# A change to a kernel

A Trainium2 kernel in Tile for eight cores. Each change is traced through the code before it is run; then its result is given, and at the end why.

## The kernel

This version passes the check below. Lines that stand in the diff are not repeated here, as marked.

~~~python
import numpy as np
import ml_dtypes
import concourse.bass as bass
from concourse import mybir
F32 = mybir.dt.float32
BF = mybir.dt.bfloat16
F16 = mybir.dt.float16
U16 = mybir.dt.uint16
ALU = mybir.AluOpType
# ... lines 10 to 15 stand in the diff
def input_shard_spec():
    return {"x": (("core_a", "core_b"), None, None, None)}
def _consts():
    p = np.arange(128)
    inv = 1.0 / 10000.0 ** (np.arange(2) / 2.0)
    n = np.arange(64)
    d = p % 8
    pos = np.where(d[:, None] < 4, (n // 8)[None, :], (n % 8)[None, :])
    ang = pos * inv[d % 2][:, None]
    f = np.zeros((128, 0), np.float32)
    cols = {}
    def add(store, name, a):
        cols[name] = (store["w"], a.shape[1])
        store["a"].append(a)
        store["w"] += a.shape[1]
    fs = {"a": [], "w": 0}
    add(fs, "cos", np.cos(ang).astype(np.float32))
    add(fs, "sin", np.sin(ang).astype(np.float32))
    h = (p % 64) // 8
    add(fs, "hmask", (h[:, None] == np.arange(8)[None, :]).astype(np.float32))
    add(fs, "eoff", np.tile(CAP * np.arange(8, dtype=np.float32)[None, :], (128, 1)))
    add(fs, "tie", np.tile(-2e-6 * np.arange(8, dtype=np.float32)[None, :], (128, 1)))
    add(fs, "qmask", (p[:, None] // 16 == np.arange(8)[None, :]).astype(np.float32))
    add(fs, "mhalf", np.full((128, 4), -0.5, np.float32))
    add(fs, "emod", (p[:, None] % 16 == p[None, :] % 16).astype(np.float32))
    add(fs, "identf", np.eye(128, dtype=np.float32))
    bs = {"a": [], "w": 0}
    add(bs, "ident", np.eye(128))
    add(bs, "eye64", (p[:, None] % 64 == np.arange(64)[None, :]) * 1.0)
    add(bs, "bneg", -1.0 * (p[:, None] // 64 == p[None, :] // 64))
    add(bs, "tri", 1.0 * (p[:, None] < p[None, :]))
    add(bs, "ones", np.ones((128, 128)))
    reg = np.where(n // 8 < 4, 0, np.where(n // 8 < 6, 1, 2))
    oh = (np.arange(3)[:, None] == reg[None, :]) * 1.0
    r1 = np.zeros((128, 128))
    r1[:3] = np.tile(oh, (1, 2))
    r2 = np.zeros((128, 512))
    r2[:3] = np.tile(-1e30 * (1 - oh), (1, 8))
    add(bs, "reg1", r1)
    add(bs, "reg2", r2)
    fa = np.concatenate(fs["a"], 1).astype(np.float32)
    ba = np.concatenate(bs["a"], 1).astype(ml_dtypes.bfloat16)
    io = np.tile(np.arange(NE * CAP)[None, :], (128, 1)).astype(np.float16)
    return fa, ba, io, cols
def kernel(tc, ins, outs):
    nc = tc.nc
    out = outs[0]
    fa, ba, io, cols = _consts()
    fa_d = nc.inline_tensor(fa, "const_f32")
    ba_d = nc.inline_tensor(ba, "const_bf16")
    io_d = nc.inline_tensor(io, "const_f16")
# ... lines 67 to 76 stand in the diff
        xf = x[0].rearrange("h w c -> (h w) c").rearrange("(t a p) c -> a p t c", a=2, p=128)
        xa = cst.tile([128, 9, 64], BF, name="xa")
        nc.sync.dma_start(out=xa[:, 6:9, :], in_=xf[bass.ds(hh, 1), :, 6:9, :].squeeze(0))
        nc.sync.dma_start(out=xa[:, 0:6, :], in_=xf[bass.ds(hh, 1), :, 0:6, :].squeeze(0))
        ba_s = cst.tile([128, ba.shape[1]], BF, name="ba_s")
        nc.scalar.dma_start(out=ba_s[:], in_=ba_d[:, :])
        fa_s = cst.tile([128, fa.shape[1]], F32, name="fa_s")
        nc.scalar.dma_start(out=fa_s[:], in_=fa_d[:, :])
        io_s = cst.tile([128, NE * CAP], F16, name="io_s")
        nc.gpsimd.dma_start(out=io_s[:], in_=io_d[:, :])
        def cf(name):
            o, w = cols[name]
            return fa_s[:, o:o + w]
        def cb(name):
            o, w = cols[name]
            return ba_s[:, o:o + w]
        wqkv = cst.tile([65, 192], BF, name="wqkv")
        nc.gpsimd.dma_start(out=wqkv[0:64, :], in_=ins["L0_conv_W_qkv"][:, :])
        nc.gpsimd.dma_start(out=wqkv[64:65, :], in_=ins["L0_conv_b_qkv"].unsqueeze(0) if hasattr(ins["L0_conv_b_qkv"], "unsqueeze") else ins["L0_conv_b_qkv"][:].unsqueeze(0))
        wp = cst.tile([65, 64], BF, name="wp")
        nc.gpsimd.dma_start(out=wp[0:64, :], in_=ins["L0_conv_W_proj"][:, :])
        nc.gpsimd.dma_start(out=wp[64:65, :], in_=ins["L0_conv_b_proj"][:].unsqueeze(0))
        rw = cst.tile([8, 64], BF, name="rw")
        nc.gpsimd.dma_start(out=rw[:], in_=ins["L0_ffn_router_w"][:, :])
        xr2 = x[0].rearrange("(r a) w c -> a r (w c)", a=2)
        xres = cst.tile([128, 3, 3, 64], BF, name="xres")
        for i in CH:
            r0 = 8 * i + 2
            segs = [(0, 8, r0)] if i < 2 else [(0, 6, r0), (6, 8, 0)]
            for (a, b, r) in segs:
# ... lines 107 to 125 stand in the diff
        nc.vector.tensor_scalar(wr4[:, :, 0, :], wv4[:, :, 1, :], -1.0, None, ALU.mult)
        nc.vector.tensor_copy(wr4[:, :, 1, :], wv4[:, :, 0, :])
        rwx = cst.tile([9, 64], F32, name="rwx")
        nc.vector.memset(rwx[:], 1.0 / 64.0)
        rsum = cst.tile([8, 1], F32, name="rsum")
# ... lines 131 to 137 stand in the diff
        rhi = cst.tile([64, 9], BF, name="rhi")
# ... lines 139 to 149 stand in the diff
        mhi = cst.tile([65, 9], BF, name="mhi")
        mlo = cst.tile([65, 9], BF, name="mlo")
        nc.vector.tensor_copy(mhi[:], m2f[:])
        nc.vector.tensor_tensor(mlo[:], m2f[:], mhi[:], ALU.subtract)
        xnT, V2, QKbd, atw = [], [], [], []
        for c in range(3):
            t = cst.tile([65, 384], BF, name=f"xnT{c}")
            nc.gpsimd.memset(t[64:65, :], 1.0)
            xnT.append(t)
            t = cst.tile([128, 3, 8, 2, 9], BF, name=f"V2{c}")
            nc.gpsimd.memset(t[:], 0.0)
            nc.gpsimd.memset(t[0:64, :, :, 0, 8:9], 1.0)
            nc.gpsimd.memset(t[64:128, :, :, 1, 8:9], 1.0)
            V2.append(t)
            t = cst.tile([128, 2, 3, 128], BF, name=f"QKbd{c}")
            nc.gpsimd.memset(t[0:64, :, :, 64:128], 0.0)
            nc.gpsimd.memset(t[64:128, :, :, 0:64], 0.0)
            QKbd.append(t)
            t = cst.tile([65, 384], BF, name=f"atw{c}")
            nc.gpsimd.memset(t[64:65, :], 1.0)
            atw.append(t)
        xg = cst.tile([128, NE, 3, CAP], BF, name="xg")
        yT = cst.tile([128, 3, NE, CAP], BF, name="yT")
        x2a = cst.tile([128, 3, 3, 64], F32, name="x2a")
        Pm = []
        gat = cst.tile([128, 3, 2, 3], F32, name="gat")
# ... lines 176 to 257 stand in the diff
            AW = atw[ci][0:64, :].rearrange("p (s w) -> p s w", s=8)
            for j in range(3):
                src = atp[:, j].rearrange("p g (s u) -> p g s u", s=8)
                for (u0, u1) in ([(0, 8)] if j < 2 else [(0, 6), (6, 8)]):
                    w0 = (16 * j + 4 + 2 * u0) % 48
                    dst = AW[:, :, w0:w0 + 2 * (u1 - u0)].rearrange("p s (u g) -> p g s u", g=2)
                    nc.scalar.copy(dst, src[:, :, :, u0:u1])
# ... lines 265 to 385 stand in the diff
                    nc.scalar.copy(yT[:, c, eb:e + 1, :], yp[:, 0:e + 1 - eb, :])
# ... lines 387 to 397 stand in the diff
                nc.tensor.matmul(pb[:, s, :], lhsT=g[64:128, 128 * s:128 * s + 128], rhs=cb("ident")[64:128, 64:128], start=True, stop=True)
            for s in range(3):
                nc.vector.scalar_tensor_tensor(o1[:, s, :], pa[:, s, :], gat[:, ci, 0, s:s + 1], x2a[:, ci, s, :], ALU.mult, ALU.add)
                nc.vector.scalar_tensor_tensor(ob[:, s, :], pb[:, s, :], gat[:, ci, 1, s:s + 1], o1[:, s, :], ALU.mult, ALU.add)
# ... lines 402 to 408 stand in the diff
        every = [cst.tile([128, 8, 192], BF, name=f"ev{c}") for c in range(3)]
        with tc.collective(replica_groups=[list(range(8))], shared_outs=[e[:] for e in every], sems=3) as cc:
            for c in range(3):
                cc.remote_dma_broadcast_einops(every[c][:], obs[c][:].rearrange("p s c -> p (s c)"), remote_sem=cc.sems[c], repeat="R p f -> S p R f")
            for c in range(3):
                cc.wait_inc(cc.sems[c], 16, acquire=[every[c][:]])
        q = 0
        for c in range(3):
            i = CH[c]
            for r in range(8):
                b, h_ = r // 2, r % 2
                segs = [(0, 8)] if i < 2 else [(0, 6), (6, 8)]
                for (a0, a1) in segs:
                    h0 = (16 * i + 4 + h_ + 2 * a0) % 48
                    dst = out[b, h0:h0 + 2 * (a1 - a0) - 1:2, :, :].rearrange("h w c -> h (w c)").rearrange("h (k d) -> h k d", k=16)
                    eng = (nc.sync, nc.gpsimd, nc.scalar, nc.gpsimd)[q % 4]
                    q += 1
                    eng.dma_start(out=dst, in_=every[c][16 * a0:16 * a1, r, :])
~~~

## The check

Each version is built for the chip and then run in the instruction-level simulator with its race detector on. The run must end, and the outputs must be finite and agree with the reference within bounds. A version can fail by a data race, a semaphore race, a deadlock, NaN or inf, wrong values, a read of memory that it has not written, or a refusal by the build. The simulator fills memory that was never written with NaN and refuses most reads of bytes that still belong to an earlier tile. Tile gives a tile its slot at its first write; tiles of one tag take their slots in the order in which the code first writes them, while other ready work may be reordered; a deadlock over slots is found when the kernel is built.

## Change 1, to the kernel above

~~~diff
--- before.py
+++ after.py
@@ -10,6 +10,7 @@
 ACT = mybir.ActivationFunctionType
 AX = mybir.AxisListType
 CAP = 144
+HT = 114
 NE = 8
 CH = (2, 0, 1)
 SCALE = 8 ** -0.5
@@ -67,10 +68,8 @@
     import contextlib
     with contextlib.ExitStack() as es:
         cst = es.enter_context(tc.sbuf_pool(name="cst", bufs=1))
-        wk = es.enter_context(tc.sbuf_pool(name="wk", bufs=2))
-        ps_s = es.enter_context(tc.psum_pool(name="ps_s", bufs=2))
-        ps_m = es.enter_context(tc.psum_pool(name="ps_m", bufs=2))
-        ps_h = es.enter_context(tc.psum_pool(name="ps_h", bufs=4))
+        wk = es.enter_context(tc.sbuf_pool(name="wk", bufs=1))
+        ps = es.enter_context(tc.psum_pool(name="ps", bufs=1))
         x = ins["x"]
         pid = nc.sync.partition_id()
         hh = pid % 2
@@ -107,19 +106,28 @@
                 nc.sync.dma_start(
                     out=xres[16 * a:16 * b, i].rearrange("p s c -> p (s c)"),
                     in_=xr2[bass.ds(hh, 1), r:r + b - a, :].squeeze(0).rearrange("r (k d) -> r k d", k=16))
-        wi = tc.dram_tile([5456, 128], BF, name="wi")
+        w13 = cst.tile([124, 44, 2, 64], BF, name="w13")
         for k, nm in ((0, "L0_ffn_w1"), (1, "L0_ffn_w3")):
-            nc.gpsimd.dma_start(out=wi[:, 64 * k:64 * k + 64], in_=ins[nm][:, :, :].rearrange("e h c -> (e h) c"))
-        w13T = cst.tile([128, 1, 5456], BF, name="w13T")
-        w2T = cst.tile([128, 6, 1024], BF, name="w2T")
-        w2r = tc.dram_tile([NE, 2, 64, 682], BF, name="w2r")
-        for d in range(2):
-            nc.gpsimd.dma_start(out=w2r[:, d].rearrange("e c h -> e (c h)"), in_=ins["L0_ffn_w2"][:, :, :].rearrange("e c h -> e (c h)"))
-        w2rf = w2r[:].rearrange("e d c h -> (e d c) h")
-        nc.sync.dma_start_transpose(out=w2T[:, 0:5, :], in_=w2rf[:, 0:640])
-        nc.sync.dma_start_transpose(out=w2T[:, 5:6, :], in_=w2rf[:, 554:682])
-        nc.vector.memset(w2T[0:86, 5, :], 0.0)
-        nc.sync.dma_start_transpose(out=w13T[:], in_=wi[:, :])
+            nc.scalar.dma_start(out=w13[:, :, k, :], in_=ins[nm][:, :, :].rearrange("e h c -> (e h) c").rearrange("(p t) c -> p t c", t=44))
+        w2n = cst.tile([128, 4, 684], BF, name="w2n")
+        nc.gpsimd.memset(w2n[:, :, 682:684], 0.0)
+        nc.sync.dma_start(out=w2n[:, :, 0:682], in_=ins["L0_ffn_w2"][:, :, :].rearrange("e c h -> (e c) h").rearrange("(g p) h -> p g h", p=128))
+        w13T = cst.tile([128, 125, 44], BF, name="w13T")
+        nc.gpsimd.memset(w13T[:, 124, :], 0.0)
+        w2T = cst.tile([HT, 4, 6, 2, 2, 64], BF, name="w2T")
+        def prep_w(q):
+            if q < 6:
+                t0, t1 = 8 * q, min(8 * q + 8, 44)
+                tp = ps.tile([128, 8, 128], BF, name="wtp", tag=f"w{q % 2}")
+                for t in range(t0, t1):
+                    nc.tensor.transpose(tp[:, t - t0, 0:124], w13[:, t].rearrange("p a c -> p (a c)"), cb("ident")[0:124, 0:124])
+                nc.scalar.copy(w13T[:, 0:124, t0:t1], tp[:, 0:t1 - t0, 0:124].rearrange("p t q -> p q t"))
+            else:
+                g = q - 6
+                tp = ps.tile([HT, 6, 128], BF, name="w2tp", tag=f"w{q % 2}")
+                for k in range(6):
+                    nc.tensor.transpose(tp[:, k, :], w2n[:, g, HT * k:HT * k + HT], cb("ident"))
+                nc.scalar.copy(w2T[:, g].rearrange("p q e d c -> p (q e) d c"), tp[:].rearrange("p q (e c) -> p (q e) c", e=2).unsqueeze(2).to_broadcast([HT, 12, 2, 64]))
         wr = cst.tile([65, 128], BF, name="wr")
         wv4 = wqkv[:, 0:128].rearrange("p (a b c) -> p a b c", b=2, c=2)
         wr4 = wr[:, :].rearrange("p (a b c) -> p a b c", b=2, c=2)
@@ -131,7 +139,7 @@
         nc.vector.tensor_reduce(rsum[:], rw[:], AX.X, ALU.add)
         nc.vector.tensor_scalar(rsum[:], rsum[:], -1.0 / 64.0, None, ALU.mult)
         nc.vector.tensor_scalar(rwx[0:8, :], rw[:], rsum[:], None, ALU.add)
-        rt_ps = ps_m.tile([64, 9], F32, name="rt_ps", tag="m")
+        rt_ps = ps.tile([64, 9], F32, name="rt_ps", tag="m1")
         nc.tensor.transpose(rt_ps[:], rwx[:], cf("identf")[0:9, 0:9])
         rwT = cst.tile([64, 9], F32, name="rwT")
         nc.vector.tensor_copy(rwT[:], rt_ps[:])
@@ -139,11 +147,11 @@
         rlo = cst.tile([64, 9], BF, name="rlo")
         nc.vector.tensor_copy(rhi[:], rwT[:])
         nc.vector.tensor_tensor(rlo[:], rwT[:], rhi[:], ALU.subtract)
-        wpt_ps = ps_m.tile([64, 66], BF, name="wpt_ps", tag="m")
+        wpt_ps = ps.tile([64, 66], BF, name="wpt_ps", tag="m1")
         nc.tensor.transpose(wpt_ps[:, 0:65], wp[:], cb("ident")[0:65, 0:65])
         wpT = cst.tile([64, 65], F32, name="wpT")
         nc.vector.tensor_copy(wpT[:], wpt_ps[:, 0:65])
-        m2_ps = ps_m.tile([65, 9], F32, name="m2_ps", tag="m")
+        m2_ps = ps.tile([65, 9], F32, name="m2_ps", tag="m1")
         nc.tensor.matmul(m2_ps[:], lhsT=wpT[:], rhs=rwT[:], start=True, stop=True)
         m2f = cst.tile([65, 9], F32, name="m2f")
         nc.vector.tensor_copy(m2f[:], m2_ps[:])
@@ -176,82 +184,81 @@
         wid = cst.tile([128, 3, 24], U16, name="wid")
         mhalf = cf("mhalf")
         def rsqrt(dst, ssq, eps):
-            v = wk.tile([128, 3], F32, name="rsv")
+            v = wk.tile([128, 3], F32, name="rsv", bufs=3)
             nc.vector.tensor_scalar(v[:], ssq, 1.0 / 64.0, eps, ALU.mult, ALU.add)
             nc.gpsimd.tensor_tensor(dst, v[:], mhalf[:, 0:3], ALU.pow)
         def attention(ci):
             i = CH[ci]
             xt = xa[:, 3 * i:3 * i + 3, :]
-            s = wk.tile([128, 3], F32, name="ln_s")
+            s = wk.tile([128, 3], F32, name=f"ln_s{ci}")
             nc.vector.tensor_reduce(s[:], xt, AX.X, ALU.add)
-            xc = wk.tile([128, 3, 64], F32, name="ln_xc")
+            xc = wk.tile([128, 3, 64], F32, name=f"ln_xc{ci}")
             nc.vector.scalar_tensor_tensor(xc[:], s[:].unsqueeze(2).to_broadcast([128, 3, 64]), -1.0 / 64.0, xt, ALU.mult, ALU.add)
-            sq = wk.tile([128, 3, 64], F32, name="ln_sq")
+            sq = wk.tile([128, 3, 64], F32, name=f"ln_sq{ci}")
             nc.scalar.activation(sq[:], xc[:], ACT.Square)
-            ssq = wk.tile([128, 3], F32, name="ln_ssq")
+            ssq = wk.tile([128, 3], F32, name=f"ln_ssq{ci}")
             nc.vector.tensor_reduce(ssq[:], sq[:], AX.X, ALU.add)
-            rs = wk.tile([128, 3], F32, name="ln_rs")
+            rs = wk.tile([128, 3], F32, name=f"ln_rs{ci}")
             rsqrt(rs[:], ssq[:], 1e-6)
-            xn = wk.tile([128, 3, 64], BF, name="xn")
+            xn = wk.tile([128, 3, 64], BF, name=f"xn{ci}")
             nc.vector.tensor_tensor(xn[:], xc[:], rs[:].unsqueeze(2).to_broadcast([128, 3, 64]), ALU.mult)
-            tp = ps_m.tile([64, 384], BF, name="tp", tag="m")
+            tp = ps.tile([64, 384], BF, name="tp", tag=f"m{ci}")
             for j in range(3):
                 nc.tensor.transpose(tp[:, 128 * j:128 * j + 128], xn[:, j, :], cb("ident"))
             XT = xnT[ci]
             nc.scalar.copy(XT[0:64, :], tp[:])
             XT3 = XT[:].rearrange("p (j t) -> p j t", j=3)
-            qk = ps_m.tile([128, 2, 192], F32, name="qk", tag="m")
-            rqk = ps_m.tile([128, 2, 192], F32, name="rqk", tag="m")
-            for (dst, w) in ((qk, wqkv), (rqk, wr)):
+            t1 = wk.tile([128, 6, 64], BF, name=f"rope1{ci}")
+            t2 = wk.tile([128, 6, 64], BF, name=f"rope2{ci}")
+            rot = wk.tile([128, 6, 64], BF, name=f"rot{ci}")
+            for (w, dst, tab, tg) in ((wqkv, t1, "cos", "m"), (wr, t2, "sin", "s")):
+                qk = ps.tile([128, 2, 192], F32, name="qk", tag=f"{tg}{ci}")
                 for a in range(2):
                     for g in range(2):
-                        nc.tensor.matmul(dst[64 * g:64 * g + 64, a, :], lhsT=w[:, 64 * a:64 * a + 64],
+                        nc.tensor.matmul(qk[64 * g:64 * g + 64, a, :], lhsT=w[:, 64 * a:64 * a + 64],
                                          rhs=XT3[:, :, 64 * g:64 * g + 64], start=True, stop=True)
-            t1 = wk.tile([128, 6, 64], BF, name="rope1")
-            t2 = wk.tile([128, 6, 64], BF, name="rope2")
-            rot = wk.tile([128, 6, 64], BF, name="rot")
-            nc.vector.tensor_tensor(t1[:], qk[:].rearrange("p a (j n) -> p (a j) n", j=3), cf("cos").unsqueeze(1).to_broadcast([128, 6, 64]), ALU.mult)
-            nc.vector.tensor_tensor(t2[:], rqk[:].rearrange("p a (j n) -> p (a j) n", j=3), cf("sin").unsqueeze(1).to_broadcast([128, 6, 64]), ALU.mult)
+                nc.vector.tensor_tensor(dst[:], qk[:].rearrange("p a (j n) -> p (a j) n", j=3), cf(tab).unsqueeze(1).to_broadcast([128, 6, 64]), ALU.mult)
             nc.vector.tensor_tensor(rot[:], t1[:], t2[:], ALU.add)
             bd = QKbd[ci]
             for g in range(2):
                 nc.gpsimd.tensor_copy(bd[64 * g:64 * g + 64, :, :, 64 * g:64 * g + 64].rearrange("p a j n -> p (a j) n"), rot[64 * g:64 * g + 64])
-            ex = wk.tile([128, 6, 8, 64], BF, name="qkex")
+            ex = wk.tile([128, 6, 8, 64], BF, name=f"qkex{ci}")
             hm = cf("hmask")
             for h in range(8):
                 nc.vector.tensor_scalar(ex[:, :, h, :], rot[:], hm[:, h:h + 1], None, ALU.mult)
-            vp = ps_m.tile([128, 3, 64], F32, name="vp", tag="m")
+            vp = ps.tile([128, 3, 64], F32, name="vp", tag=f"m{ci}")
             for j in range(3):
                 nc.tensor.matmul(vp[:, j, :], lhsT=XT[:, 128 * j:128 * j + 128], rhs=wqkv[:, 128:192], start=True, stop=True)
             v2 = V2[ci]
             for g in range(2):
                 nc.scalar.copy(v2[64 * g:64 * g + 64, :, :, g, 0:8], vp[64 * g:64 * g + 64].rearrange("p j (h d) -> p j h d", h=8))
-            pv = ps_m.tile([64, 3, 8, 2, 9], F32, name="pv", tag="m")
-            at = wk.tile([64, 3, 2, 8, 8], BF, name="at")
+            pv = ps.tile([64, 3, 8, 2, 9], F32, name="pv", tag=f"m{ci}")
+            at = wk.tile([64, 3, 2, 8, 8], BF, name=f"at{ci}")
             msk = (i == 2)
             for j in range(3):
-                S = ps_s.tile([128, 8, 64], F32, name="S", tag="s")
+                S = ps.tile([128, 8, 64], F32, name="S", tag=f"s{ci}")
                 nc.tensor.matmul(S[:].rearrange("p h n -> p (h n)"), lhsT=bd[:, 0, j, :], rhs=ex[:, 3 + j].rearrange("p h n -> p (h n)"), start=True, stop=not msk)
                 if msk:
                     nc.tensor.matmul(S[:].rearrange("p h n -> p (h n)"), lhsT=cb("reg1")[0:3, :], rhs=cb("reg2")[0:3, :], start=False, stop=True)
-                mx = wk.tile([128, 8], BF, name="mx")
+                mx = wk.tile([128, 8], BF, name=f"mx{ci}")
                 nc.vector.tensor_reduce(mx[:], S[:], AX.X, ALU.max)
-                dg = wk.tile([128, 8, 64], BF, name="dg")
+                dg = wk.tile([128, 8, 64], BF, name=f"dg{ci}")
                 nc.gpsimd.tensor_tensor(dg[:], cb("eye64").unsqueeze(1).to_broadcast([128, 8, 64]), mx[:].unsqueeze(2).to_broadcast([128, 8, 64]), ALU.mult)
-                ST = ps_s.tile([128, 8, 64], F32, name="ST", tag="s")
+                ST = ps.tile([128, 8, 64], F32, name="ST", tag=f"s{ci}")
                 STf = ST[:].rearrange("p h n -> p (h n)")
                 nc.tensor.matmul(STf, lhsT=bd[:, 1, j, :], rhs=ex[:, j].rearrange("p h n -> p (h n)"), start=True, stop=False)
                 if msk:
                     nc.tensor.matmul(STf, lhsT=cb("reg1")[0:3, :], rhs=cb("reg2")[0:3, :], start=False, stop=False)
                 nc.tensor.matmul(STf, lhsT=cb("bneg"), rhs=dg[:].rearrange("p h n -> p (h n)"), start=False, stop=True)
-                PT = wk.tile([128, 8, 64], BF, name="PT")
+                PT = wk.tile([128, 8, 64], BF, name=f"PT{ci}")
                 nc.scalar.activation(PT[:], ST[:], ACT.Exp, scale=SCALE)
                 for h in range(8):
                     nc.tensor.matmul(pv[:, j, h].rearrange("p g d -> p (g d)"), lhsT=PT[:, h, :], rhs=v2[:, j, h].rearrange("p g d -> p (g d)"), start=True, stop=True)
-                rec = wk.tile([64, 8, 2], F32, name="rec")
-                nc.vector.reciprocal(rec[:], pv[:, j, :, :, 8])
-                nc.vector.tensor_tensor(at[:, j].rearrange("p g h d -> p h g d"), pv[:, j, :, :, 0:8], rec[:].unsqueeze(3).to_broadcast([64, 8, 2, 8]), ALU.mult)
-            atp = ps_m.tile([64, 3, 2, 64], BF, name="atp", tag="m")
+            rec = wk.tile([64, 3, 8, 2], F32, name=f"rec{ci}")
+            nc.vector.reciprocal(rec[:], pv[:, :, :, :, 8])
+            for g in range(2):
+                nc.vector.tensor_tensor(at[:, :, g], pv[:, :, :, g, 0:8], rec[:, :, :, g].unsqueeze(3).to_broadcast([64, 3, 8, 8]), ALU.mult)
+            atp = ps.tile([64, 3, 2, 64], BF, name="atp", tag=f"m{ci}")
             for j in range(3):
                 for g in range(2):
                     nc.tensor.transpose(atp[:, j, g, :], at[:, j, g].rearrange("p h d -> p (h d)"), cb("ident")[0:64, 0:64])
@@ -265,121 +272,123 @@
         def route(ci):
             i = CH[ci]
             A = atw[ci][:].rearrange("p (t s) -> p t s", s=3)
-            pr = ps_m.tile([128, 3, 64], F32, name="pr", tag="m")
+            pr = ps.tile([128, 3, 64], F32, name="pr", tag=f"m{ci}")
             for s in range(3):
                 nc.tensor.matmul(pr[:, s, :], lhsT=A[:, :, s], rhs=wp[:], start=True, stop=True)
             x2 = x2a[:, ci]
             nc.vector.tensor_tensor(x2, pr[:], xres[:, i], ALU.add)
-            xrp = ps_m.tile([64, 384], BF, name="xrp", tag="m")
+            xrp = ps.tile([64, 384], BF, name="xrp", tag=f"m{ci}")
             for s in range(3):
                 nc.tensor.transpose(xrp[:, 128 * s:128 * s + 128], xres[:, i, s, :], cb("ident"))
-            xrT = wk.tile([64, 384], BF, name="xrT")
+            xrT = wk.tile([64, 384], BF, name=f"xrT{ci}")
             nc.scalar.copy(xrT[:], xrp[:])
-            raw = ps_m.tile([128, 3, 9], F32, name="raw", tag="m")
+            raw = ps.tile([128, 3, 9], F32, name="raw", tag=f"m{ci}")
             for s in range(3):
                 xs = xrT[:, 128 * s:128 * s + 128]
                 nc.tensor.matmul(raw[:, s, :], lhsT=xs, rhs=rhi[:], start=True, stop=False)
                 nc.tensor.matmul(raw[:, s, :], lhsT=xs, rhs=rlo[:], start=False, stop=False)
                 nc.tensor.matmul(raw[:, s, :], lhsT=A[:, :, s], rhs=mhi[:], start=False, stop=False)
                 nc.tensor.matmul(raw[:, s, :], lhsT=A[:, :, s], rhs=mlo[:], start=False, stop=True)
-            xc = wk.tile([128, 3, 64], F32, name="ln_xc")
-            mean = wk.tile([128, 3], F32, name="ln_m")
+            xc = wk.tile([128, 3, 64], F32, name=f"ln_xc{ci}")
+            mean = wk.tile([128, 3], F32, name=f"ln_m{ci}")
             nc.vector.tensor_copy(mean[:], raw[:, :, 8])
             nc.vector.tensor_tensor(xc[:], x2, mean[:].unsqueeze(2).to_broadcast([128, 3, 64]), ALU.subtract)
-            sq = wk.tile([128, 3, 64], F32, name="ln_sq")
+            sq = wk.tile([128, 3, 64], F32, name=f"ln_sq{ci}")
             nc.scalar.activation(sq[:], xc[:], ACT.Square)
-            ssq = wk.tile([128, 3], F32, name="ln_ssq")
+            ssq = wk.tile([128, 3], F32, name=f"ln_ssq{ci}")
             nc.vector.tensor_reduce(ssq[:], sq[:], AX.X, ALU.add)
-            rs = wk.tile([128, 3], F32, name="ln_rs")
+            rs = wk.tile([128, 3], F32, name=f"ln_rs{ci}")
             rsqrt(rs[:], ssq[:], 1e-5)
-            xn = wk.tile([128, 3, 64], BF, name="xn2")
+            xn = wk.tile([128, 3, 64], BF, name=f"xn2{ci}")
             nc.vector.tensor_tensor(xn[:], xc[:], rs[:].unsqueeze(2).to_broadcast([128, 3, 64]), ALU.mult)
             B8 = [128, 3, 8]
-            lg = wk.tile([128, 3, 8], F32, name="lg")
+            lg = wk.tile([128, 3, 8], F32, name=f"lg{ci}")
             nc.vector.tensor_tensor(lg[:], raw[:, :, 0:8], rs[:].unsqueeze(2).to_broadcast(B8), ALU.mult)
             nc.vector.tensor_tensor(lg[:], lg[:], cf("tie").unsqueeze(1).to_broadcast(B8), ALU.add)
-            t8 = wk.tile([128, 3, 8], F32, name="t8")
+            t8 = wk.tile([128, 3, 8], F32, name=f"t8{ci}")
             for s in range(3):
                 nc.vector.max(t8[:, s, :], lg[:, s, :])
-            M = wk.tile([128, 3, 8], BF, name="M")
+            d9 = wk.tile([128, 3, 9], F32, name=f"d9{ci}")
+            nc.vector.tensor_tensor(d9[:, :, 0:8], lg[:], t8[:, :, 0:1].to_broadcast(B8), ALU.subtract)
+            nc.vector.tensor_tensor(d9[:, :, 8], t8[:, :, 1], t8[:, :, 0], ALU.subtract)
+            z = wk.tile([128, 3, 9], F32, name=f"z{ci}")
+            last_exp.append(nc.scalar.activation(z[:], d9[:], ACT.Exp))
+            M = wk.tile([128, 3, 8], BF, name=f"M{ci}")
             nc.vector.tensor_tensor(M[:], lg[:], t8[:, :, 1:2].to_broadcast(B8), ALU.is_ge)
-            oh = wk.tile([128, 2, 3, 8], F32, name="oh")
+            oh = wk.tile([128, 2, 3, 8], F32, name=f"oh{ci}")
             nc.vector.tensor_tensor(oh[:, 0], lg[:], t8[:, :, 0:1].to_broadcast(B8), ALU.is_equal)
             nc.vector.tensor_tensor(oh[:, 1], M[:], oh[:, 0], ALU.subtract)
-            rk = ps_m.tile([128, 3, 8], F32, name="rk", tag="m")
+            rk = ps.tile([128, 3, 8], F32, name="rk", tag=f"m{ci}")
             for s in range(3):
                 nc.tensor.matmul(rk[:, s, :], lhsT=cb("tri"), rhs=M[:, s, :], start=True, stop=(s == 0))
                 for sp in range(s):
                     nc.tensor.matmul(rk[:, s, :], lhsT=cb("ones"), rhs=M[:, sp, :], start=False, stop=(sp == s - 1))
             B28 = [128, 2, 3, 8]
-            rks = wk.tile([128, 3, 8], F32, name="rks")
-            inv = wk.tile([128, 3, 8], F32, name="inv")
+            rks = wk.tile([128, 3, 8], F32, name=f"rks{ci}")
+            inv = wk.tile([128, 3, 8], F32, name=f"inv{ci}")
             nc.vector.tensor_scalar(inv[:], rk[:], float(CAP), -8192.0, ALU.is_ge, ALU.mult)
             nc.vector.tensor_tensor(rks[:], rk[:], cf("eoff").unsqueeze(1).to_broadcast(B8), ALU.add)
             nc.vector.tensor_tensor(rks[:], rks[:], inv[:], ALU.add)
-            tt = wk.tile(B28, F32, name="tt")
-            idr = wk.tile([128, 2, 3], F32, name="idr")
+            tt = wk.tile(B28, F32, name=f"tt{ci}")
+            idr = wk.tile([128, 2, 3], F32, name=f"idr{ci}")
             nc.vector.tensor_tensor(tt[:], oh[:], rks[:].unsqueeze(1).to_broadcast(B28), ALU.mult)
             nc.vector.tensor_reduce(idr[:], tt[:], AX.X, ALU.add)
-            P = wk.tile([128, 3, 2, NE, CAP], BF, name="P")
+            P = wk.tile([128, 3, 2, NE, CAP], BF, name=f"P{ci}")
             for s in range(3):
                 for k in range(2):
                     nc.vector.tensor_scalar(P[:, s, k].rearrange("p e c -> p (e c)"), io_s[:], idr[:, k, s:s + 1], None, ALU.is_equal)
-            xnd = wk.tile([128, 3, 2, 64], BF, name="xnd")
+            xnd = wk.tile([128, 3, 2, 64], BF, name=f"xnd{ci}")
             nc.gpsimd.tensor_copy(xnd[:], xn[:].unsqueeze(2).to_broadcast([128, 3, 2, 64]))
             for (e0, e1) in ((0, 3), (3, 6), (6, 8)):
-                gp = ps_m.tile([128, 3, CAP], F32, name="gp", tag="m")
+                gp = ps.tile([128, 3, CAP], F32, name="gp", tag=f"m{ci}")
                 for s in range(3):
                     for k in range(2):
                         nc.tensor.matmul(gp[:, 0:e1 - e0, :].rearrange("p e c -> p (e c)"), lhsT=xnd[:, s].rearrange("p a c -> p (a c)"),
                                          rhs=P[:, s, k, e0:e1, :].rearrange("p e c -> p (e c)"), start=(s + k == 0), stop=(s + k == 3))
                 nc.scalar.copy(xg[:, e0:e1, ci, :], gp[:, 0:e1 - e0, :])
-            d9 = wk.tile([128, 3, 9], F32, name="d9")
-            nc.vector.tensor_tensor(d9[:, :, 0:8], lg[:], t8[:, :, 0:1].to_broadcast(B8), ALU.subtract)
-            nc.vector.tensor_tensor(d9[:, :, 8], t8[:, :, 1], t8[:, :, 0], ALU.subtract)
-            z = wk.tile([128, 3, 9], F32, name="z")
-            last_exp.append(nc.scalar.activation(z[:], d9[:], ACT.Exp))
-            Z = wk.tile([128, 3], F32, name="Z")
+            Z = wk.tile([128, 3], F32, name=f"Z{ci}")
             nc.vector.tensor_reduce(Z[:], z[:, :, 0:8], AX.X, ALU.add)
-            den = wk.tile([128, 3], F32, name="den")
+            den = wk.tile([128, 3], F32, name=f"den{ci}")
             nc.vector.scalar_tensor_tensor(den[:], Z[:], 1e-9, z[:, :, 8], ALU.mult, ALU.add)
             nc.vector.tensor_scalar(den[:], den[:], 1.0, None, ALU.add)
             G = gat[:, ci]
             nc.vector.reciprocal(G[:, 0, :], den[:])
             nc.vector.tensor_tensor(G[:, 1, :], G[:, 0, :], z[:, :, 8], ALU.mult)
-            val = wk.tile([128, 2, 3], F32, name="val")
+            val = wk.tile([128, 2, 3], F32, name=f"val{ci}")
             nc.vector.tensor_scalar(val[:], idr[:], 0.0, None, ALU.is_ge)
             nc.vector.tensor_tensor(G, G, val[:], ALU.mult)
-            idx = wk.tile([128, 2, 3], F32, name="idx")
+            idx = wk.tile([128, 2, 3], F32, name=f"idx{ci}")
             nc.vector.tensor_scalar(idx[:], idr[:], 0.0, None, ALU.max)
-            D = wk.tile([128, 6, 8], F32, name="D")
+            D = wk.tile([128, 6, 8], F32, name=f"D{ci}")
             nc.vector.tensor_tensor(D[:], idx[:].rearrange("p k s -> p (k s)").unsqueeze(2).to_broadcast([128, 6, 8]), cf("qmask").unsqueeze(1).to_broadcast([128, 6, 8]), ALU.mult)
-            wp_ps = ps_m.tile([128, 24], F32, name="wp_ps", tag="m")
-            wp_ps2 = ps_m.tile([128, 24], F32, name="wp_ps2", tag="m")
+            wp_ps = ps.tile([128, 24], F32, name="wp_ps", tag=f"m{ci}")
+            wp_ps2 = ps.tile([128, 24], F32, name="wp_ps2", tag=f"s{ci}")
             nc.tensor.matmul(wp_ps[:], lhsT=cf("emod"), rhs=D[:, 0:3, :].rearrange("p a b -> p (a b)"), start=True, stop=True)
             nc.tensor.matmul(wp_ps2[:], lhsT=cf("emod"), rhs=D[:, 3:6, :].rearrange("p a b -> p (a b)"), start=True, stop=True)
             nc.vector.tensor_copy(wid[0:64, ci, :], wp_ps[0:64, :])
             nc.vector.tensor_copy(wid[64:128, ci, :], wp_ps2[64:128, :])
+        HB = [("w0", "w1"), ("s0", "s1"), ("s2", "m2")]
         def ffn(c):
-            w13F = w13T[:, 0, :]
+            w13F = w13T[:].rearrange("p a t -> p (a t)")
             for e in range(NE):
                 if e % 3 == 0:
-                    yp = ps_m.tile([128, 3, CAP], F32, name="yp", tag="m")
+                    yp = ps.tile([128, 3, CAP], F32, name="yp", tag="m0")
                 for q0 in (0, 3):
-                    h1 = ps_h.tile([128, 3, CAP], F32, name="h1", tag="h")
-                    h3 = ps_h.tile([128, 3, CAP], F32, name="h3", tag="h")
+                    hb = HB[(2 * (NE * c + e) + q0 // 3) % 3]
+                    h1 = ps.tile([HT, 3, CAP], F32, name="h1", tag=hb[0])
+                    h3 = ps.tile([HT, 3, CAP], F32, name="h3", tag=hb[1])
                     for q in range(q0, q0 + 3):
-                        r = 682 * e + (128 * q if q < 5 else 554)
+                        r = 682 * e + HT * q
                         for (hp, lo) in ((h1, 0), (h3, 64)):
-                            nc.tensor.matmul(hp[:, q - q0, :], lhsT=w13F[lo:lo + 64, r:r + 128],
+                            nc.tensor.matmul(hp[:, q - q0, :], lhsT=w13F[lo:lo + 64, r:r + HT],
                                              rhs=xg[lo:lo + 64, e, c, :], start=True, stop=True)
-                    hs_t = wk.tile([128, 3, CAP], BF, name="hsil", bufs=3)
-                    hh_t = wk.tile([128, 3, CAP], BF, name="hprod", bufs=3)
+                    hs_t = wk.tile([HT, 3, CAP], BF, name="hsil", bufs=4)
+                    hh_t = wk.tile([HT, 3, CAP], BF, name="hprod", bufs=4)
                     with tc.issue_after(last_exp[-1].ins):
                         nc.scalar.activation(hs_t[:], h1[:], ACT.Silu)
                     nc.vector.tensor_tensor(hh_t[:], hs_t[:], h3[:], ALU.mult)
                     for q in range(q0, q0 + 3):
-                        nc.tensor.matmul(yp[:, e % 3, :], lhsT=w2T[:, q, 128 * e:128 * e + 128],
+                        nc.tensor.matmul(yp[:, e % 3, :], lhsT=w2T[:, e // 2, q, e % 2].rearrange("p d c -> p (d c)"),
                                          rhs=hh_t[:, q - q0, :], start=(q == 0), stop=(q == 5))
                 if e % 3 == 2 or e == NE - 1:
                     eb = e - e % 3
@@ -387,11 +396,11 @@
         obs = []
         last_exp = []
         def combine(ci):
-            g = wk.tile([128, 384], BF, name="yg")
+            g = wk.tile([128, 384], BF, name="yg", bufs=2)
             nc.gpsimd.indirect_copy(g[:], yT[:, ci].rearrange("p e c -> p (e c)"), wid[:, ci, :], True)
-            pa = ps_m.tile([128, 3, 64], F32, name="pa", tag="m")
-            pb = ps_m.tile([128, 3, 64], F32, name="pb", tag="m")
-            o1 = wk.tile([128, 3, 64], F32, name="o1")
+            pab = ps.tile([128, 2, 3, 64], F32, name="pab", tag="m1")
+            pa, pb = pab[:, 0], pab[:, 1]
+            o1 = wk.tile([128, 3, 64], F32, name="o1", bufs=2)
             ob = cst.tile([128, 3, 64], BF, name=f"ob{ci}")
             for s in range(3):
                 nc.tensor.matmul(pa[:, s, :], lhsT=g[0:64, 128 * s:128 * s + 128], rhs=cb("ident")[0:64, 0:64], start=True, stop=True)
@@ -402,7 +411,10 @@
             obs.append(ob)
         for ci in range(3):
             attention(ci)
+        for ci in range(3):
             route(ci)
+            for q in range(4 * ci, min(10, 4 * ci + 4)):
+                prep_w(q)
         for ci in range(3):
             ffn(ci)
             combine(ci)
~~~

### Trace

1. The diff, in order.
   - `HT = 114` is new.
   - Pools: `wk` gets `bufs=1`; one PSUM pool `ps` with `bufs=1` replaces three.
   - Weights: the DRAM tiles and DMA transposes go; `w13`, `w2n`, `w13T`, `w2T` and `prep_w` (tags w0, w1) come.
   - `rt_ps`, `wpt_ps`, `m2_ps` take tag m1.
   - `attention`: per-ci names, tags m{ci} and s{ci}; `rec` and `at` are batched after the j loop.
   - `route`: per-ci names; the `d9`/`z` block moves up; `wp_ps2` takes s{ci}.
   - `ffn`: bank pairs from `HB`, 114-row hidden tiles, `yp` on m0.
   - `combine`: `pab` on m1 replaces `pa` and `pb`.
   - The driver runs all attentions, then the routes with `prep_w` between them.

2. PSUM space. The tags are w0, w1, m0, m1, m2, s0, s1, s2: eight slots of one bank each. Sizes: `wtp` 8*128*2 = 2048 bytes, `S` 8*64*4 = 2048, `gp` and `h1` 3*144*4 = 1728, `pv` 432*4 = 1728, `pab` 2*3*64*4 = 1536. Eight banks exist and no tile exceeds 2 KiB, so the pool fits exactly.

3. SBUF space. Per ci, `P` is 13824 bytes, `qkex` 6144, and the rest about 11 KB, so about 31 KB and 92 KB for three. Shared `wk` tiles (`hsil` and `hprod`, 4*864 each, plus `yg` and `o1`) add about 10 KB. In `cst`, `w13` is 11264, `w13T` 11000, `w2T` 6144, `w2n` 5472, `xg` and `yT` 6912 each, `every` 9216, and the others near 30 KB. The total is near 190 KB against about 208 KiB usable. The margin exceeds 5 KiB.

4. Is `w13T` indexed rightly? 5456 = 124*44, and `(p t) c` puts row 44p+t at partition p, position t. Transposing `w13[:, t]` ([124,128]) gives w1 channels on partitions 0-63 and w3 on 64-127. The copy writes `w13T[:, 0:124, t0:t1]`, so the flat index a*44+t is the row number. Trips: q=0 covers t 0-7; q=5 covers 40-43. The largest read is e=7, q=5: 4774+570 = 5344 up to 5458. Columns 5456 and 5457 lie in `w13T[:, 124, :]`, zeroed by `memset`. No unwritten byte is read.

5. Do two extra hidden rows spoil the sums? 6*114 = 684, so for e<7 rows 682 and 683 belong to the next expert and yield finite values. `w2n[:, :, 682:684]` is zero, so their `w2T` rows are zero. For q=6..9, g = 0..3 and partition (e%2)*64+c of `w2n` becomes the column; the broadcast copy duplicates c over d. `w2T[:, e // 2, q, e % 2]` then gives 128 columns over K=114, matching `hh_t`. The values hold.

6. Operand legality. The transposes write BF from BF input, as transposes may; 124 and 128 columns are even and step one. The GpSimd additions touch SBUF only. The HWDGE loads of w1, w3 and w2 into BF cannot cast. `x` already loads into BF through `nc.sync`, so BF inputs are plausible; the weights' dtype itself is not printed.

7. Slot order on single-buffer tags. Attention on m0: `tp`, `qk`, `vp`, `pv`, `atp`; each predecessor's last reader (scalar copy, rope multiply, `v2` copy, `at` multiplies) needs nothing from a later m0 tile. On s0: sin product, then `S`, `ST` for j=0,1,2; `S` is freed by the `mx` reduce, which precedes `dg` and so the last `ST` matmul. Route: `pr`, `xrp`, `raw`, `rk`, `gp` three times, `wp_ps`. `raw` is freed by `mean` and `lg`. No cycle appears.

8. `ffn` bank pairs: the index (2*(8c+e)+q0//3)%3 runs 0,1,2,0 and at the last trip (c=2, e=7, q0=3) is 47%3 = 2, i.e. `("s2", "m2")`. `yp` holds m0, in no pair. `h1` uses SBUF rows 0-63 and `h3` rows 64-127, each in its own bank. The different row tiles are therefore kept out of a common bank here.

9. Name reuse with `bufs=1`: `ln_xc{ci}` in `route` follows the attention copy, whose last reader is `xn{ci}`. `z` is written earlier and read later, under its own name. `last_exp` exists before any call to `route`. `pv[:, :, :, :, 8]` has shape [64,3,8,2], equal to `rec`; both `at` writes are [64,3,8,8]. These close.

10. `combine`: what do the two halves share now? `pab = ps.tile([128, 2, 3, 64], F32, name="pab", tag="m1")`, then `pa, pb = pab[:, 0], pab[:, 1]`. Bytes 0-767 are `pa`, 768-1535 are `pb`, one bank, all 128 partitions. The writers are `nc.tensor.matmul(pa[:, s, :], lhsT=g[0:64, ...` and `nc.tensor.matmul(pb[:, s, :], lhsT=g[64:128, ...`. K=64 at start partition 0 is row tile 0; K=64 at partition 64 is row tile 64. Before, the tiles were separate and so in separate banks.

11. Does anything order these two? For the `pa` matmul and the `pb` matmul of any s and ci, both `lhsT` slices come from the same `g`, both are TensorE, and their columns are disjoint. The Trainium skill's PSUM page says different row tiles cannot access the same bank at the same time, that the hardware does not arbitrate, and that software must synchronize them. The TensorE page says matmuls on different row groups overlap, starting about 4 ns apart; in-order start and end does not keep them from overlapping. Tile gives two TensorE instructions of one tensor queue order only, which is enough except across row tiles. No semaphore or other-engine step stands between them, and N=64 fp32 columns exceeds the four at which the error was measured. This suspicion does not close.

12. Other same-bank matmuls: `raw` mixes K=64 and K=65, and `S` mixes K=128 and K=3, all starting at partition 0, so their rows overlap and they cannot run side by side. `qk` uses different column tiles on common rows, which is allowed. Only `pab` joins disjoint row tiles.

13. Weighing: the weight re-layout, slots and space hold. The `pab` merge puts two unordered row tiles into one bank in every `combine`, on every schedule. The forecast is a PSUM bank conflict reported as a data race; an unseen dtype is the lesser risk.

Verdict before the run: it fails with a data race (chance of passing: 14 in 100).

### Result

The version failed with a data race.

~~~text
concourse.bass_interp.WorkerRaceCondition: Worker process crashed during simulation: 1 (exit code 1), 2 (exit code 1), 3 (exit code 1), 4 (exit code 1), 5 (exit code 1), 6 (exit code 1), 7 (exit code 1), 8 (exit code 1)
Worker 1 raised bass_rust.PsumBankConflict: PSUM bank conflict (core 0): PE WRITE(pab_1295) and the earlier PE WRITE(pab_1295) both use PSUM bank 0, partitions 0-31, and nothing orders them: the earlier instruction is PE instruction #1090 and engine PE is only synchronized with PE instructions through #1042. PSUM collision: two Tensor Engine matmuls from different row tiles (stationary operands at SBUF partitions 0 and 64, tiling mode 64x128) write the same PSUM bank quadrant (partitions 0-127 and 0-127) without ordering. The PE array runs different row tiles of one tiling mode concurrently; o [cut]
Prior Instruction I-1298 :  PE Matmult out=[dt.float32@pab_1295_set:[[384, 128], [1, 64]]] in=[dt.bfloat16@ba_s_108_set:[[1216, 64], [1, 64]], dt.bfloat16@yg_1293_set:[[384, 64], [1, 128]]] start_tensor_calc=True stop_tensor_calc=True tile_size=(64, 128) tile_position=(0, 0) ldweights=False  layer=timed_kernel
Current Instruction I-1299 :  PE Matmult out=[dt.float32@pab_1295_set+192:[[384, 128], [1, 64]]] in=[dt.bfloat16@ba_s_108_set+77888:[[1216, 64], [1, 64]], dt.bfloat16@yg_1293_set+24576:[[384, 64], [1, 128]]] start_tensor_calc=True stop_tensor_calc=True tile_size=(64, 128) tile_position=(64, 0) ldweights=False  layer=timed_kernel
Prior Instruction Traceback:
File "kernel.py", line 420, in kernel
combine(ci)
File "kernel.py", line 406, in combine
nc.tensor.matmul(pa[:, s, :], lhsT=g[0:64, 128 * s:128 * s + 128], rhs=cb("ident")[0:64, 0:64], start=True, stop=True)
~~~

## Trying a fix

Steps 10 and 11 found this: the message's I-1298 and I-1299 write `pab_1295`, bank 0, from SBUF partitions 0 and 64, with PE #1090 unordered. All eight banks are tagged, so one K=128 product with `ident` fills both halves from one row tile.

~~~diff
--- before.py
+++ after.py
@@ -399,11 +399,10 @@
             g = wk.tile([128, 384], BF, name="yg", bufs=2)
             nc.gpsimd.indirect_copy(g[:], yT[:, ci].rearrange("p e c -> p (e c)"), wid[:, ci, :], True)
-            pab = ps.tile([128, 2, 3, 64], F32, name="pab", tag="m1")
-            pa, pb = pab[:, 0], pab[:, 1]
+            pab = ps.tile([128, 3, 2, 64], F32, name="pab", tag="m1")
+            pa, pb = pab[:, :, 0], pab[:, :, 1]
             o1 = wk.tile([128, 3, 64], F32, name="o1", bufs=2)
             ob = cst.tile([128, 3, 64], BF, name=f"ob{ci}")
             for s in range(3):
-                nc.tensor.matmul(pa[:, s, :], lhsT=g[0:64, 128 * s:128 * s + 128], rhs=cb("ident")[0:64, 0:64], start=True, stop=True)
-                nc.tensor.matmul(pb[:, s, :], lhsT=g[64:128, 128 * s:128 * s + 128], rhs=cb("ident")[64:128, 64:128], start=True, stop=True)
+                nc.tensor.matmul(pab[:, s].rearrange("p k c -> p (k c)"), lhsT=g[:, 128 * s:128 * s + 128], rhs=cb("ident"), start=True, stop=True)
             for s in range(3):
                 nc.vector.scalar_tensor_tensor(o1[:, s, :], pa[:, s, :], gat[:, ci, 0, s:s + 1], x2a[:, ci, s, :], ALU.mult, ALU.add)
~~~

Multiplying by the full identity returns columns 0-63 from `g` rows 0-63 and columns 64-127 from rows 64-127, so the values stay the same. Every writer of `pab` is now one full-height row tile. The tile still takes 1536 bytes on m1, and no tag order changes. The remaining risk is a wrong value or race later in the run that the first stop hid; the trace's steps 4, 5 and 8 argue against one. Chance of passing: 88 in 100.

The patched version passed the check.

The pass confirms that one K=128 product into `pab` clears the report and keeps the values within bounds; it was not run on a chip. The patch cures the fault: a single row tile writes the bank, and no ordering is added. It gives up two separate 64-row products, while the merged bank stays. Another place to mend was `pb` in a tile of its own on tag m0, after `yp` is copied out.

## Why change 1 failed

The deciding rule, from the Trainium skill's PSUM page: different row tiles of one tiling mode may not write one bank quadrant unordered. Before the change, `pa` and `pb` had separate `ps_m` tiles, hence separate banks. A chip would be harmed: the page measured error 1004 for this pairing from four fp32 columns per matmul, and these write 64. This kernel on a chip: not run.

The trace in hindsight. The trace's forecast was right. Steps 10 and 11 decided it.

Step 3 is false in "`w2T` 6144": `[HT, 4, 6, 2, 2, 64]` holds 6144 elements per partition, which in BF are 12288 bytes. The build ended without a space refusal.

Step 3's `cst` "others near 30 KB" is too high: those tiles sum to 25760 bytes. The two errors nearly cancel, so the total near 190 KB holds. The weights' dtype doubt of step 6 is settled: the build took the loads, and the patched version has the same ones. The first simulation stopped in `combine`, so the failing version's output values were not compared; the patched version keeps the weight layout and the slots, and its outputs agreed with the reference.

To carry over. When two PSUM tiles are merged into one bank, compare the start partitions and heights of the operands of every matmul writing it: K=64 slices at 0 and 64 are different row tiles, which queue order does not keep apart.
